# A change to a kernel

A Trainium2 kernel in raw Bass. Each change is traced through the code before it is run; then its result is given, and at the end why.

## The inputs

The reference program's inputs, by name, type and shape:

~~~text
x: float32 [32, 64, 256]
ctx_512: float32 [32, 1601, 64]
L0_xattn_Wq: float32 [256, 256]
L0_xattn_Wkv_expand: float32 [512, 64]
L0_xattn_Wout: float32 [256, 256]
L0_attn_Wq: float32 [256, 2048]
L0_attn_Wk: float32 [256, 512]
L0_attn_Wv: float32 [256, 512]
L0_attn_Wo: float32 [2048, 256]
L0_ffn_norm_w: float32 [256]
L0_ffn_w_gv: float32 [2048, 256]
L0_ffn_w_out: float32 [256, 1024]
~~~

## The kernel

This version passes the check below. Parts that the changes do not touch are left out, as marked.

~~~python
from contextlib import ExitStack
import numpy as np
import concourse.bass as bass
from concourse import mybir
F32 = mybir.dt.float32
F32R = mybir.dt.float32r
BF16 = mybir.dt.bfloat16
ALU = mybir.AluOpType
ACT = mybir.ActivationFunctionType
AX = mybir.AxisListType
ADD_ALL = bass.bass_isa.ReduceOp.add
P = 128
BATCH, SQ, D = 32, 64, 256
L = 64
ROWS = BATCH * SQ
TILES = ROWS // P
CT = 4
CHUNKS = TILES // CT
CR = CT * P
CB = CR // SQ
KD = D // P
XH, XD = 16, 16
OCT = 8
XV = XD + 1
AH, AG, AD = 16, 4, 128
PAIRS = AH // 2
GH = AH // AG
FH = 4 * D
FK = FH // P
EPS = 1e-5
QB = 127.0
ROUND = 1.5 * 2.0 ** 23
PIECE = 512
K_BANK = (0, 1, 3, 0)
V_BANK = (1, 3, 0, 1)
UN = 6
HN = 5
def build(nc, x, ctxT, x_wqT, x_wkT, x_wvT, x_woutT, a_wq, a_wk, a_wv, a_wo, f_norm, f_wgvT, f_woutT,
          c_ident, c_causal, c_cosq, c_cosk, out):
    es = ExitStack()
    with es:
        def sb(name, shape, dt=F32):
            return es.enter_context(nc.sbuf_tensor(name, shape, dt))
        def sem(name):
            return es.enter_context(nc.semaphore(name))
        xres = sb("xres", [P, TILES, D])
        ident = sb("ident", [P, P])
        ident_bf = sb("ident_bf", [P, P], BF16)
        causal = sb("causal", [P, SQ])
        cosq = sb("cosq", [P, SQ])
        cosk = sb("cosk", [P, SQ])
        power = sb("power", [P, 2 * CT])
        round_bias = sb("round_bias", [P, 1])
        bn = sb("bn", [P, CT, 6])
        mv_c = sb("mv_c", [P, CT, 2])
        carrier = sb("carrier", [P, 4 + CHUNKS])
        mv = sb("mv", [P, TILES, 2])
        veps = sb("veps", [P, 4, TILES])
        rstd = sb("rstd", [P, 4, TILES])
        hn = sb("hn", [P, CT, D])
        hT_hi = sb("hT_hi", [P, KD, CR], F32R)
        hT_lo = sb("hT_lo", [P, KD, CR], F32R)
        stage = sb("stage", [P, 2, PIECE])
# ... lines 64 to 69 left out
        wgv = sb("wgv", [P, KD, 2 * FH], BF16)
# ... lines 71 to 78 left out
        wscale = sb("wscale", [P, 2])
        winv = sb("winv", [P, 2])
        with ExitStack() as p1:
            def sb1(name, shape, dt=F32):
                return p1.enter_context(nc.sbuf_tensor(name, shape, dt))
# ... lines 84 to 95 left out
        with ExitStack() as p2:
            def sb2(name, shape, dt=F32):
                return p2.enter_context(nc.sbuf_tensor(name, shape, dt))
            kT = sb2("kT", [P, AG, CR])
            vpad = sb2("vpad", [P, 2, CT, AG * AD])
            oT_hi = sb2("oT_hi", [P, 2, GH, CR], F32R)
            oT_lo = sb2("oT_lo", [P, 2, GH, CR], F32R)
        with ExitStack() as p3:
            def sb3(name, shape, dt=F32):
                return p3.enter_context(nc.sbuf_tensor(name, shape, dt))
            norm_w = sb3("norm_w", [P, D])
            u_sb = sb3("u_sb", [P, 2, D])
            ur_sb = sb3("ur_sb", [P, 2, D])
            uq_sb = sb3("uq_sb", [P, 2, D], BF16)
            uT_sb = sb3("uT_sb", [P, 2, D], BF16)
            ln_sb = sb3("ln_sb", [P, 2, D])
            rowf = sb3("rowf", [P, 2, 8])
            silu = sb3("silu", [P, FH])
            hid = sb3("hid", [P, 2, FH])
            hidr = sb3("hidr", [P, 2, FH])
            hidq = sb3("hidq", [P, 2, FH], BF16)
            hidT = sb3("hidT", [P, 2, FH], BF16)
        psum = es.enter_context(nc.psum_tensor("psum", [P, 8, 512], F32))
        s_x = [sem(f"x_loaded{i}") for i in range(CHUNKS)]
# ... lines 120 to 123 left out
        s_pieceused = sem("piece_used")
        s_out = sem("output_stored")
        s_norm = sem("norm_weights_loaded")
# ... lines 127 to 139 left out
        s_rstd = sem("rstd_ready")
# ... lines 141 to 190 left out
        p2_ye = sem("p2_yT_in_sbuf")
        p2_yt = sem("p2_y_ready")
        p2_x = sem("p2_residual_updated")
        p3_u = sem("p3_row_steps")
        p3_t = sem("p3_rows_scaled")
        p3_q = sem("p3_rows_quantised")
        p3_qT = sem("p3_rows_transposed")
        p3_qe = sem("p3_rowsT_in_sbuf")
        p3_gv = sem("p3_gate_value_ready")
        p3_sg = sem("p3_silu_ready")
        p3_h = sem("p3_hidden_steps")
        p3_t2 = sem("p3_hidden_scaled")
        p3_q2 = sem("p3_hidden_quantised")
        p3_hT = sem("p3_hidden_transposed")
        p3_he = sem("p3_hiddenT_in_sbuf")
        p3_o = sem("p3_down_ready")
        p3_r = sem("p3_residual_steps")
        p3_y = sem("p3_output_ready")
# ... lines 209 to 212 left out
        s2_sb = sc_sb[:, 0, CR:2 * CR]
        yT_sb = sc_sb[:, 1, :].rearrange("p (c r) -> p c r", c=KD)
        pT2 = pT_sb[:, :, :].rearrange("p g (t n) -> p g t n", t=CT)
        def bank(i, n=1):
            return psum[:, i:i + n, :].rearrange("p b n -> p (b n)")
        def f32(ap):
            return ap.bitcast(F32)
        x_d = x.rearrange("(t p) c -> p t c", p=P)
        out_d = out.rearrange("(t p) c -> p t c", p=P)
        def k_on_p(w):
            return w.rearrange("(k p) n -> p k n", p=P)
        gv_flat = f_wgvT.rearrange("(p k) n -> p (k n)", p=P)
        fo_flat = f_woutT.rearrange("(p k) n -> p (k n)", p=P)
        wq_d, wk_d, wv_d, wo_d, gv_d, fo_d = (k_on_p(w) for w in (a_wq, a_wk, a_wv, a_wo, f_wgvT, f_woutT))
        def cols(dram, sbuf_list, k, n0):
            return dram[:, k, n0:n0 + PIECE], [t[:, k, n0:n0 + PIECE] for t in sbuf_list]
# ... lines 229 to 237 left out
        N_ATT, N_MLP = len(att_pieces), len(mlp_pieces)
        def transpose(dst, src, idn):
            return nc.tensor.matmul(dst, src, idn, start=True, stop=True, is_transpose=True)
        block = es.enter_context(nc.Block())
        @block.sync
        def _(sp):
            for c in range(CHUNKS):
                sp.dma_start(xres[:, c * CT:(c + 1) * CT, :],
                             x_d[:, c * CT:(c + 1) * CT, :]).then_inc(s_x[c], 16)
            def load_piece(i):
                if i >= 2:
                    sp.wait_ge(s_pieceused, i - 1)
                dst, src = stage[:, i % 2, :], (att_pieces + mlp_pieces)[i][0]
                if len(src.shape) == 3:
                    dst = dst.rearrange("p (k n) -> p k n", k=src.shape[1])
                sp.dma_start(dst, src).then_inc(s_piece[i % 2], 16)
            for c in range(CHUNKS):
                sp.wait_ge(p1_ke, c + 1)
                if c == 0:
                    sp.wait_ge(s_zero, 7)
                for h in range(OCT):
                    rows = slice(h * XD, (h + 1) * XD)
                    for m in range(KD):
                        sp.dma_start(kbd[rows, m, :, h, :],
                                     kraw[rows, m, :].rearrange("p (b k) -> p b k", b=CB)
                                     ).then_inc(p1_kbd, 16)
                for i in range(c * N_ATT // CHUNKS, (c + 1) * N_ATT // CHUNKS):
                    load_piece(i)
            for i in range(N_ATT, N_ATT + N_MLP):
                load_piece(i)
            sp.wait_ge(p2_x, TILES)
            sp.dma_start(norm_w[:, :], f_norm.to_broadcast([P, D])).then_inc(s_norm, 16)
            with sp.Fori(0, CHUNKS) as it:
                sp.wait_ge(p3_y, it * CT + CT)
                sp.dma_start(out_d[:, bass.ds(it * CT, CT), :],
                             xres[:, bass.ds(it * CT, CT), :]).then_inc(s_out, 16)
            sp.wait_ge(s_out, 16 * CHUNKS)
        @block.gpsimd
        def _(pool):
            pool.wait_ge(s_zero, 4)
            def inv_root(use, c, ready, n_uses=1):
                pool.wait_ge(s_mv, ready)
                sl = slice(c * CT, (c + 1) * CT)
                nc.gpsimd.tensor_tensor(rstd[:, use:use + n_uses, sl], veps[:, use:use + n_uses, sl],
                                        power[:, 0:n_uses * CT].rearrange("p (u t) -> p u t", u=n_uses),
                                        ALU.pow).then_inc(s_rstd, 1)
            def split(i):
                hi, lo = att_pieces[i][1]
                pool.wait_ge(s_piece[i % 2], 16 * (i // 2 + 1))
                nc.gpsimd.tensor_scalar(hi, stage[:, i % 2, :], 1.0, None, ALU.mult).then_inc(s_psplit, 1)
                pool.wait_ge(s_psplit, i + 1)
                nc.gpsimd.tensor_tensor(lo, stage[:, i % 2, :], f32(hi), ALU.subtract).then_inc(s_pieceused, 1)
            inv_root(0, 0, 1)
            for c in range(CHUNKS):
                for i in range(c * N_ATT // CHUNKS, (c + 1) * N_ATT // CHUNKS):
                    split(i)
                if c + 1 < CHUNKS:
                    inv_root(0, c + 1, 2 * c + 2)
                if c + 1 == CHUNKS:
                    pool.wait_ge(s_abs, 2 * CHUNKS)
                    nc.gpsimd.partition_all_reduce(wtot[:, :, :].rearrange("p w c -> p (w c)"),
                                                   wabs[:, :, :].rearrange("p w c -> p (w c)"),
                                                   P, ADD_ALL).then_inc(s_tot, 1)
                inv_root(1, c, min(2 * c + 3, 2 * CHUNKS))
            pool.wait_ge(s_scale, 1)
            for i, (src, (dst,), which) in enumerate(mlp_pieces):
                n, b = N_ATT + i, (N_ATT + i) % 2
                pool.wait_ge(s_piece[b], 16 * (n // 2 + 1))
                st = stage[:, b, :]
                nc.gpsimd.tensor_scalar(st, st, winv[:, which:which + 1], 1.0,
                                        ALU.mult, ALU.min).then_inc(s_pq, 1)
                pool.wait_ge(s_pq, 2 * i + 1)
                nc.gpsimd.tensor_scalar(st, st, -1.0, ROUND, ALU.max, ALU.add).then_inc(s_pq, 1)
                pool.wait_ge(s_pq, 2 * i + 2)
                nc.gpsimd.tensor_scalar(dst, st, -ROUND, None, ALU.add).then_inc(s_pieceused, 1)
            for c in range(CHUNKS):
                inv_root(2, c, 2 * CHUNKS + c + 1, n_uses=2)
            for t in range(TILES):
                i = t % 2
                pool.wait_ge(p3_u, UN * (t + 1))
                pool.wait_ge(s_rstd, 2 * CHUNKS + t // CT + 1)
                nc.gpsimd.tensor_scalar(ln_sb[:, i, :], xres[:, t, :], mv[:, t, 0:1], rstd[:, 2, t:t + 1],
                                        ALU.subtract, ALU.mult).then_inc(p3_r, 1)
                pool.wait_ge(p3_r, 2 * t + 1)
                nc.gpsimd.tensor_tensor(xres[:, t, :], xres[:, t, :], ln_sb[:, i, :],
                                        ALU.add).then_inc(p3_r, 1)
                pool.wait_ge(p3_t2, t + 1)
                if t >= 2:
                    pool.wait_ge(p3_hT, t - 1)
                nc.gpsimd.tensor_scalar(hidq[:, i, :], hidr[:, i, :], -ROUND, None,
                                        ALU.add).then_inc(p3_q2, 1)
        @block.scalar
        def _(act):
            for dst, src in ((ident, c_ident), (causal, c_causal), (cosq, c_cosq),
# ... lines 332 to 339 left out
            def load_ctx(c):
                act.dma_start(ctx_c[0:L, :], ctxT[:, bass.ds(c * CR, CR)]).then_inc(s_ctx, 16)
            def k_front(c):
                act.wait_ge(p1_k, c + 1)
                nc.scalar.copy(kraw[:, :, :], bank(0, 2)).then_inc(p1_ke, 1)
            def h_front(c):
                act.wait_ge(p1_hT, c + 1)
                nc.scalar.copy(hT_hi[:, :, :], bank(2, 2)).then_inc(p1_hi, 1)
            def q_front(c):
                act.wait_ge(p1_q, c + 1)
                nc.scalar.mul(qT_sb[:, :], bank(2, 2), XD ** -0.5).then_inc(p1_qe, 1)
            def phase_1(it, more):
                if more:
# ... lines 353 to 355 left out
                act.dma_start(kraw[:, :, :].rearrange("p k n -> p (k n)"),
                              gv_flat[:, bass.ds(it * 2 * PIECE, 2 * PIECE)]).then_inc(s_fpiece, 16)
                act.dma_start(fstage[:, :],
                              fo_flat[:, bass.ds(it * PIECE, PIECE)]).then_inc(s_fpiece, 16)
                def exp_scores(j):
                    act.wait_ge(p1_sh, it * CT + j + 1)
                    nc.scalar.activation(sc_sb[:, j % 2, :], sc_sb[:, j % 2, :],
                                         ACT.Exp).then_inc(p1_p, 1)
                def evacuate_probs(j):
                    act.wait_ge(p1_pT, it * CT + j + 1)
                    nc.scalar.copy(pT_sb[:, j % 2, :], bank(4, 2)).then_inc(p1_pe, 1)
                def evacuate_oT(j):
                    act.wait_ge(p1_oT, it * CT + j + 1)
                    nc.scalar.copy(xoT[:, :, :], psum[:, 7, D:2 * D]).then_inc(p1_oe, 1)
# ... lines 370 to 399 left out
            def h_front(c):
                act.wait_ge(p2_hT, c + 1)
                nc.scalar.copy(hT_hi[:, :, :], bank(0, 2)).then_inc(p2_hi, 1)
# ... lines 403 to 408 left out
            def phase_2(it, more):
                def softmax_and_probs(s):
                    act.wait_ge(p2_sh, it * PAIRS + s + 1)
                    nc.scalar.activation(s2_sb, s2_sb, ACT.Exp).then_inc(p2_e, 1)
                def evacuate_probs(s):
                    act.wait_ge(p2_pT, it * PAIRS + s + 1)
                    g, e = s // 2, s % 2
                    nc.scalar.copy(pT2[:, g % 2, :, e * P:(e + 1) * P],
                                   bank(2).rearrange("p (t n) -> p t n", t=CT)).then_inc(p2_pe, 1)
                def evacuate_o(g, t):
                    act.wait_ge(p2_o, (it * AG + g) * CT + t + 1)
                    nc.scalar.copy(oT_hi[:, g % 2, :, t * P:(t + 1) * P].rearrange("p h (b q) -> p h b q", b=2),
                                   bank(4 + t % 2).rearrange("p (b h q) -> p h b q", b=2, h=GH)
                                   ).then_inc(p2_oh, 1)
                def evacuate_scores(s):
                    act.wait_ge(p2_sT, it * PAIRS + s + 1)
                    nc.scalar.copy(sT_sb, bank(2)).then_inc(p2_se, 1)
                for s in range(PAIRS):
                    g = s // 2 - 1
                    if s >= 1:
                        softmax_and_probs(s - 1)
                    if s % 2 == 1 and g >= 0:
                        evacuate_o(g, 2)
                        evacuate_o(g, 3)
                    if s >= 1:
                        evacuate_probs(s - 1)
                    evacuate_scores(s)
                    if s % 2 == 0 and g >= 0:
                        evacuate_o(g, 0)
                        evacuate_o(g, 1)
                softmax_and_probs(PAIRS - 1)
                if more:
                    h_front(it + 1)
                evacuate_probs(PAIRS - 1)
                for t in range(CT):
                    evacuate_o(AG - 1, t)
                if more:
                    v_front(it + 1, 0)
                    v_front(it + 1, 1)
                act.wait_ge(p2_y, it + 1)
                nc.scalar.copy(yT_sb[:, :, :], bank(6, 2)).then_inc(p2_ye, 1)
                if more:
                    v_front(it + 1, 2)
                    v_front(it + 1, 3)
            act.wait_ge(p1_x, TILES)
            h_front(0)
            for j in range(CT):
# ... lines 456 to 458 left out
            phase_2(CHUNKS - 1, False)
            nc.scalar.preload_act_table(ACT.Silu)
            act.wait_ge(p2_x, TILES)
            with act.Fori(0, CHUNKS) as it:
                def scale_rows(j):
                    act.wait_ge(p3_u, (it * CT + j + 1) * UN)
                    nc.scalar.activation(ur_sb[:, j % 2, :], u_sb[:, j % 2, :], ACT.Identity,
                                         bias=round_bias[:, 0:1], scale=rowf[:, j % 2, 1:2]).then_inc(p3_t, 1)
                def evacuate_rowsT(j):
                    act.wait_ge(p3_qT, it * CT + j + 1)
                    nc.scalar.copy(uT_sb[:, j % 2, :], psum[:, 0, 0:P].bitcast(BF16)).then_inc(p3_qe, 1)
                def evacuate_hiddenT(j):
                    act.wait_ge(p3_hT, it * CT + j + 1)
                    nc.scalar.copy(hidT[:, j % 2, :], psum[:, 1, :].bitcast(BF16)).then_inc(p3_he, 1)
                for j in range(CT + 1):
                    if j == 0:
                        scale_rows(0)
                        evacuate_rowsT(0)
                    if j < CT:
                        act.wait_ge(p3_gv, it * CT + j + 1)
                        nc.scalar.activation(silu[:, :], bank(4, 2), ACT.Silu,
                                             scale=rowf[:, j % 2, 2:3]).then_inc(p3_sg, 1)
                    if j >= 1:
                        evacuate_hiddenT(j - 1)
                    if j + 1 < CT:
                        scale_rows(j + 1)
                        evacuate_rowsT(j + 1)
                    if j < CT:
                        act.wait_ge(p3_h, (it * CT + j + 1) * HN)
                        nc.scalar.activation(hidr[:, j % 2, :], hid[:, j % 2, :], ACT.Identity,
                                             bias=round_bias[:, 0:1], scale=rowf[:, j % 2, 5:6]
                                             ).then_inc(p3_t2, 1)
        @block.vector
        def _(dve):
            nc.vector.memset(xwk[:, :], 0.0).then_inc(s_zero, 1)
            nc.vector.memset(xwv[:, :], 0.0).then_inc(s_zero, 1)
            nc.vector.memset(ctx_c[:, :], 0.0).then_inc(s_zero, 1)
            nc.vector.memset(power[:, :], -0.5).then_inc(s_zero, 1)
            nc.vector.memset(round_bias[:, :], ROUND)
            nc.vector.memset(vbd[:, :, :, :, :], 0.0).then_inc(s_zero, 1)
            dve.wait_ge(s_zero, 5)
            nc.vector.memset(vbd[0:SQ, :, :, 0, XD:XV], 1.0)
            nc.vector.memset(vbd[SQ:P, :, :, 1, XD:XV], 1.0).then_inc(s_zero, 1)
            nc.vector.memset(kbd[:, :, :, :, :], 0.0).then_inc(s_zero, 1)
            dve.wait_ge(s_const, 16 * 4)
            nc.vector.tensor_copy(ident_bf[:, :], ident[:, :]).then_inc(s_set_dve, 1)
            dve.wait_ge(s_w1, 16 * 4)
            nc.vector.tensor_copy(xwq_hi[:, :, :], xwq_raw).then_inc(s_set_dve, 1)
            dve.wait_ge(s_set_dve, 2)
            nc.vector.tensor_tensor(xwq_lo[:, :, :], xwq_raw, f32(xwq_hi[:, :, :]),
                                    ALU.subtract).then_inc(s_set_dve, 1)
            def chunk_stats(use, first, n):
                for j in range(CT):
                    nc.vector.bn_stats(bn[:, j, :], xres[:, first + j, :]).then_inc(s_stat, 1)
                dve.wait_ge(s_stat, n * 2 * CT + CT)
                nc.vector.memset(carrier[:, 0:1], 0.0)
# ... lines 515 to 522 left out
                nc.vector.tensor_scalar(mv[:, bass.ds(first, CT), :], mv_c[:, :, :],
                                        1.0, None, ALU.mult).then_inc(s_mv, 1)
            def normalise(use, it, done):
                for j in range(CT):
                    nc.vector.tensor_scalar(hn[:, j, :], xres[:, it * CT + j, :],
                                            mv[:, it * CT + j, 0:1], rstd[:, use, bass.ds(it * CT + j, 1)],
                                            ALU.subtract, ALU.mult).then_inc(done, 1)
            def per_head(ap, n):
                return ap.unsqueeze(2).to_broadcast([P, ap.shape[1], n])
            def low_half(hi_ready, lo_ready, banks, c):
                dve.wait_ge(hi_ready, c + 1)
                nc.vector.tensor_tensor(hT_lo[:, :, :].rearrange("p k r -> p (k r)"), bank(banks, 2),
                                        f32(hT_hi[:, :, :]).rearrange("p k r -> p (k r)"),
                                        ALU.subtract).then_inc(lo_ready, 1)
            def v_front(c):
                dve.wait_ge(p1_v, c + 1)
# ... lines 539 to 566 left out
                def update_residual(j):
                    n = it * CT + j
                    dve.wait_ge(p1_y, n + 1)
                    nc.vector.tensor_tensor(xres[:, n, :], xres[:, n, :], psum[:, 7, 0:D],
                                            ALU.add).then_inc(p1_x, 1)
# ... lines 572 to 618 left out
            def per_batch(cos):
                return cos[:, :].unsqueeze(1).to_broadcast([P, CB, SQ])
            def k_front(c, g):
                dve.wait_ge(p2_k, c * AG + g + 1)
                nc.vector.tensor_tensor(kT[:, g, :].rearrange("p (b k) -> p b k", b=CB),
                                        bank(K_BANK[g]).rearrange("p (b k) -> p b k", b=CB),
                                        per_batch(cosk), ALU.mult).then_inc(p2_ke, 1)
            def phase_2(it, more):
# ... lines 627 to 649 left out
                    def rows(ap):
                        return ap[:, g % 2, :, t * P:(t + 1) * P].rearrange("p h (b q) -> p h b q", b=2)
# ... lines 652 to 654 left out
                for i in range(PAIRS):
# ... lines 656 to 666 left out
                    if more and i == PAIRS - 2:
                        dve.wait_ge(s_rstd, 2 * CHUNKS)
                        normalise(1, it + 1, p2_hn)
                softmax(PAIRS - 1)
# ... lines 671 to 683 left out
                for j in range(CT):
                    n = it * CT + j
                    nc.vector.tensor_tensor(xres[:, n, :], xres[:, n, :],
                                            psum[:, 2 + j // 2, (j % 2) * D:(j % 2 + 1) * D],
                                            ALU.add).then_inc(p2_x, 1)
                dve.wait_ge(p2_x, it * CT + CT)
                nc.vector.memset(carrier[:, 2:3], 0.0)
                chunk_stats(2, it * CT, it + 2 * CHUNKS)
            dve.wait_ge(s_rstd, 2 * CHUNKS)
            normalise(1, 0, p2_hn)
            low_half(p2_hi, p2_lo, 0, 0)
# ... lines 695 to 697 left out
                phase_2(it, True)
            phase_2(CHUNKS - 1, False)
            dve.wait_ge(s_norm, 16)
            with dve.Fori(0, CHUNKS) as it:
                dve.wait_ge(s_rstd, it + 2 * CHUNKS + 1)
                def row_factors(amax, scale, alpha, which, sem_, base):
                    dve.wait_ge(sem_, base)
                    nc.vector.tensor_scalar(amax, amax, 1e-5, 1.0 / QB, ALU.max, ALU.mult).then_inc(sem_, 1)
                    dve.wait_ge(sem_, base + 1)
                    nc.vector.reciprocal(scale, amax).then_inc(sem_, 1)
                    nc.vector.tensor_scalar(alpha, amax, wscale[:, which:which + 1], None,
                                            ALU.mult).then_inc(sem_, 1)
                def norm_rows(j):
                    n, i = it * CT + j, j % 2
                    nc.vector.tensor_scalar(u_sb[:, i, :], xres[:, n, :], mv[:, n, 0:1],
                                            rstd[:, 3, bass.ds(n, 1)], ALU.subtract, ALU.mult).then_inc(p3_u, 1)
                    dve.wait_ge(p3_u, n * UN + 1)
                    nc.vector.tensor_tensor(u_sb[:, i, :], u_sb[:, i, :], norm_w[:, :],
                                            ALU.mult).then_inc(p3_u, 1)
                    dve.wait_ge(p3_u, n * UN + 2)
                    nc.vector.tensor_reduce(rowf[:, i, 0:1], u_sb[:, i, :], AX.X, ALU.max,
                                            apply_absolute_value=True).then_inc(p3_u, 1)
                    row_factors(rowf[:, i, 0:1], rowf[:, i, 1:2], rowf[:, i, 2:3], 0, p3_u, n * UN + 3)
                def round_rows(j):
                    dve.wait_ge(p3_t, it * CT + j + 1)
                    nc.vector.tensor_scalar(uq_sb[:, j % 2, :], ur_sb[:, j % 2, :], -ROUND, None,
                                            ALU.add).then_inc(p3_q, 1)
                def hidden(j):
                    n, i = it * CT + j, j % 2
                    dve.wait_ge(p3_sg, n + 1)
                    nc.vector.scalar_tensor_tensor(hid[:, i, :], bank(2, 2), rowf[:, i, 2:3], silu[:, :],
                                                   ALU.mult, ALU.mult).then_inc(p3_h, 1)
                    dve.wait_ge(p3_h, n * HN + 1)
                    nc.vector.tensor_reduce(rowf[:, i, 4:5], hid[:, i, :], AX.X, ALU.max,
                                            apply_absolute_value=True).then_inc(p3_h, 1)
                    row_factors(rowf[:, i, 4:5], rowf[:, i, 5:6], rowf[:, i, 6:7], 1, p3_h, n * HN + 2)
                def finish(j):
                    n, i = it * CT + j, j % 2
                    dve.wait_ge(p3_o, n + 1)
                    dve.wait_ge(p3_r, 2 * n + 2)
                    nc.vector.scalar_tensor_tensor(xres[:, n, :], psum[:, 6, 0:D], rowf[:, i, 6:7],
                                                   xres[:, n, :], ALU.mult, ALU.add).then_inc(p3_y, 1)
                norm_rows(0)
                round_rows(0)
                for j in range(CT):
                    if j + 1 < CT:
                        norm_rows(j + 1)
                    hidden(j)
                    if j + 1 < CT:
                        round_rows(j + 1)
                    if j >= 1:
                        finish(j - 1)
                finish(CT - 1)
        @block.tensor
        def _(pe):
            def three_passes(dst, w_hi, w_lo, m_hi, m_lo, k, nk=KD):
                nc.tensor.matmul(dst, w_hi, m_hi, start=k == 0, stop=False)
                nc.tensor.matmul(dst, w_lo, m_hi, start=False, stop=False)
                return nc.tensor.matmul(dst, w_hi, m_lo, start=False, stop=k == nk - 1)
# ... lines 757 to 889 left out
            def phase_2(it, more):
# ... lines 891 to 1010 left out
                last.then_inc(p2_yt, 1)
            pe.wait_ge(s_pieceused, N_ATT)
            pe.wait_ge(s_set_dve, 4)
            pe.wait_ge(p1_x, TILES)
            transpose_rows(0, 0, p2_hn, p2_hT)
            pe.wait_ge(p2_lo, 1)
# ... lines 1017 to 1030 left out
                phase_2(it, True)
            phase_2(CHUNKS - 1, False)
            pe.wait_ge(s_pieceused, N_ATT + N_MLP)
            with pe.Fori(0, CHUNKS) as it:
                def transpose_rows_q(j):
                    pe.wait_ge(p3_q, it * CT + j + 1)
                    for k in range(KD):
                        last = transpose(psum[:, 0, k * P // 2:(k + 1) * P // 2].bitcast(BF16),
                                         uq_sb[:, j % 2, k * P:(k + 1) * P], ident_bf[:, :])
                    last.then_inc(p3_qT, 1)
                def gate_value(j):
                    pe.wait_ge(p3_qe, it * CT + j + 1)
                    if j >= 1:
                        pe.wait_ge(p3_sg, it * CT + j)
                        pe.wait_ge(p3_h, (it * CT + j - 1) * HN + 1)
                    for c in (2, 3, 0, 1):
                        for k in range(KD):
                            last = nc.tensor.matmul(bank(2 + c), uT_sb[:, j % 2, k * P:(k + 1) * P],
                                                    wgv[:, k, c * 512:(c + 1) * 512],
                                                    start=k == 0, stop=k == KD - 1)
                    last.then_inc(p3_gv, 1)
                def transpose_hidden(j):
                    pe.wait_ge(p3_q2, it * CT + j + 1)
                    for k in range(FK):
                        last = transpose(psum[:, 1, k * P // 2:(k + 1) * P // 2].bitcast(BF16),
                                         hidq[:, j % 2, k * P:(k + 1) * P], ident_bf[:, :])
                    last.then_inc(p3_hT, 1)
                def down(j):
                    pe.wait_ge(p3_he, it * CT + j + 1)
                    if j >= 1:
                        pe.wait_ge(p3_y, it * CT + j)
                    for k in range(FK):
                        last = nc.tensor.matmul(psum[:, 6, 0:D], hidT[:, j % 2, k * P:(k + 1) * P],
                                                wdown[:, k, :], start=k == 0, stop=k == FK - 1)
                    last.then_inc(p3_o, 1)
                transpose_rows_q(0)
                for j in range(CT):
                    gate_value(j)
                    if j >= 1:
                        transpose_hidden(j - 1)
                    if j + 1 < CT:
                        transpose_rows_q(j + 1)
                    if j >= 1:
                        down(j - 1)
                transpose_hidden(CT - 1)
                down(CT - 1)
def _constants():
    f32 = np.float32
    keys, parts = np.arange(SQ), np.arange(P)
    causal = np.where(keys[None, :] <= (parts % SQ)[:, None], f32(0), np.finfo(f32).min).astype(f32)
    inv = (f32(1.0) / f32(10000.0) ** (np.arange(0, AD, 2, dtype=f32) / f32(AD))).astype(f32)
    freqs = keys.astype(f32)[None, :] * np.concatenate([inv, inv])[:, None]
    cos = np.cos(freqs).astype(f32)
    return {"c_ident": np.eye(P, dtype=f32), "c_causal": causal, "c_cosq": cos,
            "c_cosk": (cos * f32(2.0 * AD ** -0.5)).astype(f32)}
def kernel(x, ctx_512, L0_xattn_Wq, L0_xattn_Wkv_expand, L0_xattn_Wout, L0_attn_Wq, L0_attn_Wk, L0_attn_Wv,
# ... lines 1087 to 1108 left out
    args = [nc.dram_tensor(k, v.shape, F32, kind="ExternalInput").ap() for k, v in arrays.items()]
    out = nc.dram_tensor("out", (ROWS, D), F32, kind="ExternalOutput").ap()
# ... lines 1111 to 1114 left out
~~~

## The check

Each version is built for the chip and then run in the instruction-level simulator with its race detector on. The run must end, and the outputs must be finite and agree with the reference within bounds. A version can fail by a data race, a semaphore race, a deadlock, NaN or inf, wrong values, a read of memory that it has not written, or a refusal by the build. The simulator fills memory that was never written with NaN and refuses most reads of bytes that still belong to an earlier tile.

## Change 1, to the kernel above

~~~diff
--- before.py
+++ after.py
@@ -27,14 +27,16 @@
 GH = AH // AG
 FH = 4 * D
 FK = FH // P
+HALF = FH // 2
 EPS = 1e-5
 QB = 127.0
+H0_MAX, H1_MAX, STEP, INV, WORTH = 0, 1, 2, 4, 6
 ROUND = 1.5 * 2.0 ** 23
 PIECE = 512
 K_BANK = (0, 1, 3, 0)
 V_BANK = (1, 3, 0, 1)
-UN = 6
-HN = 5
+U = 4
+FACTORS = 3
 def build(nc, x, ctxT, x_wqT, x_wkT, x_wvT, x_woutT, a_wq, a_wk, a_wv, a_wo, f_norm, f_wgvT, f_woutT,
           c_ident, c_causal, c_cosq, c_cosk, out):
     es = ExitStack()
@@ -51,6 +53,7 @@
         cosk = sb("cosk", [P, SQ])
         power = sb("power", [P, 2 * CT])
         round_bias = sb("round_bias", [P, 1])
+        unround_bias = sb("unround_bias", [P, 1])
         bn = sb("bn", [P, CT, 6])
         mv_c = sb("mv_c", [P, CT, 2])
         carrier = sb("carrier", [P, 4 + CHUNKS])
@@ -100,20 +103,15 @@
             vpad = sb2("vpad", [P, 2, CT, AG * AD])
             oT_hi = sb2("oT_hi", [P, 2, GH, CR], F32R)
             oT_lo = sb2("oT_lo", [P, 2, GH, CR], F32R)
+            norm_w = sb2("norm_w", [P, D])
+            uT_sb = sb2("uT_sb", [P, 2, D], BF16)
+            rowf = sb2("rowf", [P, U, 8])
         with ExitStack() as p3:
             def sb3(name, shape, dt=F32):
                 return p3.enter_context(nc.sbuf_tensor(name, shape, dt))
-            norm_w = sb3("norm_w", [P, D])
-            u_sb = sb3("u_sb", [P, 2, D])
-            ur_sb = sb3("ur_sb", [P, 2, D])
-            uq_sb = sb3("uq_sb", [P, 2, D], BF16)
-            uT_sb = sb3("uT_sb", [P, 2, D], BF16)
-            ln_sb = sb3("ln_sb", [P, 2, D])
-            rowf = sb3("rowf", [P, 2, 8])
-            silu = sb3("silu", [P, FH])
+            silu = sb3("silu", [P, 2, HALF])
             hid = sb3("hid", [P, 2, FH])
             hidr = sb3("hidr", [P, 2, FH])
-            hidq = sb3("hidq", [P, 2, FH], BF16)
             hidT = sb3("hidT", [P, 2, FH], BF16)
         psum = es.enter_context(nc.psum_tensor("psum", [P, 8, 512], F32))
         s_x = [sem(f"x_loaded{i}") for i in range(CHUNKS)]
@@ -191,16 +189,19 @@
         p2_ye = sem("p2_yT_in_sbuf")
         p2_yt = sem("p2_y_ready")
         p2_x = sem("p2_residual_updated")
-        p3_u = sem("p3_row_steps")
-        p3_t = sem("p3_rows_scaled")
-        p3_q = sem("p3_rows_quantised")
+        p3_n = sem("p3_rows_centred")
+        p3_u = sem("p3_rows_weighted")
+        p3_um = sem("p3_rows_max_ready")
+        p3_f = sem("p3_factor_steps")
+        p3_t = sem("p3_rows_rounded")
         p3_qT = sem("p3_rows_transposed")
         p3_qe = sem("p3_rowsT_in_sbuf")
         p3_gv = sem("p3_gate_value_ready")
         p3_sg = sem("p3_silu_ready")
-        p3_h = sem("p3_hidden_steps")
-        p3_t2 = sem("p3_hidden_scaled")
-        p3_q2 = sem("p3_hidden_quantised")
+        p3_h = sem("p3_hidden_ready")
+        p3_hm = sem("p3_hidden_max_ready")
+        p3_mm = sem("p3_hidden_max_joined")
+        p3_t2 = sem("p3_hidden_rounded")
         p3_hT = sem("p3_hidden_transposed")
         p3_he = sem("p3_hiddenT_in_sbuf")
         p3_o = sem("p3_down_ready")
@@ -213,12 +214,20 @@
         s2_sb = sc_sb[:, 0, CR:2 * CR]
         yT_sb = sc_sb[:, 1, :].rearrange("p (c r) -> p c r", c=KD)
         pT2 = pT_sb[:, :, :].rearrange("p g (t n) -> p g t n", t=CT)
+        u_sb = hn
+        ur_sb = stage[:, 0, :].rearrange("p (i d) -> p i d", i=2)
+        ln_sb = stage[:, 1, :].rearrange("p (i d) -> p i d", i=2)
         def bank(i, n=1):
             return psum[:, i:i + n, :].rearrange("p b n -> p (b n)")
         def f32(ap):
             return ap.bitcast(F32)
         x_d = x.rearrange("(t p) c -> p t c", p=P)
         out_d = out.rearrange("(t p) c -> p t c", p=P)
+        def steps(c):
+            peeled = isinstance(c, int)
+            return range(-3 if peeled and c == 0 else 0, CT + 2 if peeled and c == CHUNKS - 1 else CT)
+        def has(c, o):
+            return not isinstance(c, int) or 0 <= c * CT + o < TILES
         def k_on_p(w):
             return w.rearrange("(k p) n -> p k n", p=P)
         gv_flat = f_wgvT.rearrange("(p k) n -> p (k n)", p=P)
@@ -312,20 +321,17 @@
                 nc.gpsimd.tensor_scalar(dst, st, -ROUND, None, ALU.add).then_inc(s_pieceused, 1)
             for c in range(CHUNKS):
                 inv_root(2, c, 2 * CHUNKS + c + 1, n_uses=2)
+            pool.wait_ge(s_norm, 16)
             for t in range(TILES):
                 i = t % 2
-                pool.wait_ge(p3_u, UN * (t + 1))
-                pool.wait_ge(s_rstd, 2 * CHUNKS + t // CT + 1)
+                pool.wait_ge(p3_n, t + 1)
+                nc.gpsimd.tensor_tensor(u_sb[:, t % U, :], u_sb[:, t % U, :], norm_w[:, :],
+                                        ALU.mult).then_inc(p3_u, 1)
                 nc.gpsimd.tensor_scalar(ln_sb[:, i, :], xres[:, t, :], mv[:, t, 0:1], rstd[:, 2, t:t + 1],
                                         ALU.subtract, ALU.mult).then_inc(p3_r, 1)
                 pool.wait_ge(p3_r, 2 * t + 1)
                 nc.gpsimd.tensor_tensor(xres[:, t, :], xres[:, t, :], ln_sb[:, i, :],
                                         ALU.add).then_inc(p3_r, 1)
-                pool.wait_ge(p3_t2, t + 1)
-                if t >= 2:
-                    pool.wait_ge(p3_hT, t - 1)
-                nc.gpsimd.tensor_scalar(hidq[:, i, :], hidr[:, i, :], -ROUND, None,
-                                        ALU.add).then_inc(p3_q2, 1)
         @block.scalar
         def _(act):
             for dst, src in ((ident, c_ident), (causal, c_causal), (cosq, c_cosq),
@@ -459,35 +465,65 @@
             phase_2(CHUNKS - 1, False)
             nc.scalar.preload_act_table(ACT.Silu)
             act.wait_ge(p2_x, TILES)
-            with act.Fori(0, CHUNKS) as it:
-                def scale_rows(j):
-                    act.wait_ge(p3_u, (it * CT + j + 1) * UN)
-                    nc.scalar.activation(ur_sb[:, j % 2, :], u_sb[:, j % 2, :], ACT.Identity,
-                                         bias=round_bias[:, 0:1], scale=rowf[:, j % 2, 1:2]).then_inc(p3_t, 1)
-                def evacuate_rowsT(j):
-                    act.wait_ge(p3_qT, it * CT + j + 1)
-                    nc.scalar.copy(uT_sb[:, j % 2, :], psum[:, 0, 0:P].bitcast(BF16)).then_inc(p3_qe, 1)
-                def evacuate_hiddenT(j):
-                    act.wait_ge(p3_hT, it * CT + j + 1)
-                    nc.scalar.copy(hidT[:, j % 2, :], psum[:, 1, :].bitcast(BF16)).then_inc(p3_he, 1)
-                for j in range(CT + 1):
-                    if j == 0:
-                        scale_rows(0)
-                        evacuate_rowsT(0)
-                    if j < CT:
-                        act.wait_ge(p3_gv, it * CT + j + 1)
-                        nc.scalar.activation(silu[:, :], bank(4, 2), ACT.Silu,
-                                             scale=rowf[:, j % 2, 2:3]).then_inc(p3_sg, 1)
-                    if j >= 1:
+            act.wait_ge(s_pieceused, N_ATT + N_MLP)
+            def phase_3(c):
+                def round_rows(o):
+                    t = c * CT + o
+                    act.wait_ge(p3_f, FACTORS * t + 2)
+                    if has(c, o - 2):
+                        act.wait_ge(p3_qT, t - 1)
+                    nc.scalar.activation(ur_sb[:, o % 2, :], u_sb[:, o % U, :], ACT.Identity,
+                                         bias=round_bias[:, 0:1],
+                                         scale=rowf[:, (o - 2) % U, INV:INV + 1]).then_inc(p3_t, 1)
+                def evacuate_rowsT(o):
+                    t = c * CT + o
+                    act.wait_ge(p3_qT, t + 1)
+                    if has(c, o - 2):
+                        act.wait_ge(p3_gv, 2 * t - 2)
+                    nc.scalar.activation(uT_sb[:, o % 2, :], psum[:, 6, 0:D], ACT.Identity,
+                                         bias=unround_bias[:, 0:1]).then_inc(p3_qe, 1)
+                def gate(o, h):
+                    t = c * CT + o
+                    act.wait_ge(p3_gv, 2 * t + h + 1)
+                    if h == 0:
+                        act.wait_ge(p3_f, FACTORS * t + 3)
+                    if has(c, o - 1):
+                        act.wait_ge(p3_h, 2 * t + h - 1)
+                    nc.scalar.activation(silu[:, h, :], bank(2 * h), ACT.Silu,
+                                         scale=rowf[:, (o - 2) % U, WORTH:WORTH + 1]).then_inc(p3_sg, 1)
+                def round_hidden(o):
+                    t = c * CT + o
+                    act.wait_ge(p3_f, FACTORS * t + 2 * FACTORS + 2)
+                    if has(c, o - 2):
+                        act.wait_ge(p3_hT, t - 1)
+                    i = o % 2
+                    nc.scalar.activation(hidr[:, i, :], hid[:, i, :], ACT.Identity,
+                                         bias=round_bias[:, 0:1],
+                                         scale=rowf[:, o % U, INV + 1:INV + 2]).then_inc(p3_t2, 1)
+                def evacuate_hiddenT(o):
+                    t = c * CT + o
+                    act.wait_ge(p3_hT, t + 1)
+                    if has(c, o - 2):
+                        act.wait_ge(p3_o, t - 1)
+                    nc.scalar.activation(hidT[:, o % 2, :], bank(4, 2), ACT.Identity,
+                                         bias=unround_bias[:, 0:1]).then_inc(p3_he, 1)
+                for j in steps(c):
+                    if has(c, j - 1):
+                        round_hidden(j - 1)
+                    if has(c, j):
+                        gate(j, 0)
+                    if has(c, j + 1):
+                        round_rows(j + 1)
+                    if has(c, j):
+                        gate(j, 1)
+                    if has(c, j + 1):
+                        evacuate_rowsT(j + 1)
+                    if has(c, j - 1):
                         evacuate_hiddenT(j - 1)
-                    if j + 1 < CT:
-                        scale_rows(j + 1)
-                        evacuate_rowsT(j + 1)
-                    if j < CT:
-                        act.wait_ge(p3_h, (it * CT + j + 1) * HN)
-                        nc.scalar.activation(hidr[:, j % 2, :], hid[:, j % 2, :], ACT.Identity,
-                                             bias=round_bias[:, 0:1], scale=rowf[:, j % 2, 5:6]
-                                             ).then_inc(p3_t2, 1)
+            phase_3(0)
+            with act.Fori(1, CHUNKS - 1) as it:
+                phase_3(it)
+            phase_3(CHUNKS - 1)
         @block.vector
         def _(dve):
             nc.vector.memset(xwk[:, :], 0.0).then_inc(s_zero, 1)
@@ -495,6 +531,7 @@
             nc.vector.memset(ctx_c[:, :], 0.0).then_inc(s_zero, 1)
             nc.vector.memset(power[:, :], -0.5).then_inc(s_zero, 1)
             nc.vector.memset(round_bias[:, :], ROUND)
+            nc.vector.memset(unround_bias[:, :], -ROUND)
             nc.vector.memset(vbd[:, :, :, :, :], 0.0).then_inc(s_zero, 1)
             dve.wait_ge(s_zero, 5)
             nc.vector.memset(vbd[0:SQ, :, :, 0, XD:XV], 1.0)
@@ -698,56 +735,78 @@
                 phase_2(it, True)
             phase_2(CHUNKS - 1, False)
             dve.wait_ge(s_norm, 16)
-            with dve.Fori(0, CHUNKS) as it:
-                dve.wait_ge(s_rstd, it + 2 * CHUNKS + 1)
-                def row_factors(amax, scale, alpha, which, sem_, base):
-                    dve.wait_ge(sem_, base)
-                    nc.vector.tensor_scalar(amax, amax, 1e-5, 1.0 / QB, ALU.max, ALU.mult).then_inc(sem_, 1)
-                    dve.wait_ge(sem_, base + 1)
-                    nc.vector.reciprocal(scale, amax).then_inc(sem_, 1)
-                    nc.vector.tensor_scalar(alpha, amax, wscale[:, which:which + 1], None,
-                                            ALU.mult).then_inc(sem_, 1)
-                def norm_rows(j):
-                    n, i = it * CT + j, j % 2
-                    nc.vector.tensor_scalar(u_sb[:, i, :], xres[:, n, :], mv[:, n, 0:1],
-                                            rstd[:, 3, bass.ds(n, 1)], ALU.subtract, ALU.mult).then_inc(p3_u, 1)
-                    dve.wait_ge(p3_u, n * UN + 1)
-                    nc.vector.tensor_tensor(u_sb[:, i, :], u_sb[:, i, :], norm_w[:, :],
-                                            ALU.mult).then_inc(p3_u, 1)
-                    dve.wait_ge(p3_u, n * UN + 2)
-                    nc.vector.tensor_reduce(rowf[:, i, 0:1], u_sb[:, i, :], AX.X, ALU.max,
-                                            apply_absolute_value=True).then_inc(p3_u, 1)
-                    row_factors(rowf[:, i, 0:1], rowf[:, i, 1:2], rowf[:, i, 2:3], 0, p3_u, n * UN + 3)
-                def round_rows(j):
-                    dve.wait_ge(p3_t, it * CT + j + 1)
-                    nc.vector.tensor_scalar(uq_sb[:, j % 2, :], ur_sb[:, j % 2, :], -ROUND, None,
-                                            ALU.add).then_inc(p3_q, 1)
-                def hidden(j):
-                    n, i = it * CT + j, j % 2
-                    dve.wait_ge(p3_sg, n + 1)
-                    nc.vector.scalar_tensor_tensor(hid[:, i, :], bank(2, 2), rowf[:, i, 2:3], silu[:, :],
-                                                   ALU.mult, ALU.mult).then_inc(p3_h, 1)
-                    dve.wait_ge(p3_h, n * HN + 1)
-                    nc.vector.tensor_reduce(rowf[:, i, 4:5], hid[:, i, :], AX.X, ALU.max,
-                                            apply_absolute_value=True).then_inc(p3_h, 1)
-                    row_factors(rowf[:, i, 4:5], rowf[:, i, 5:6], rowf[:, i, 6:7], 1, p3_h, n * HN + 2)
-                def finish(j):
-                    n, i = it * CT + j, j % 2
-                    dve.wait_ge(p3_o, n + 1)
-                    dve.wait_ge(p3_r, 2 * n + 2)
-                    nc.vector.scalar_tensor_tensor(xres[:, n, :], psum[:, 6, 0:D], rowf[:, i, 6:7],
-                                                   xres[:, n, :], ALU.mult, ALU.add).then_inc(p3_y, 1)
-                norm_rows(0)
-                round_rows(0)
-                for j in range(CT):
-                    if j + 1 < CT:
-                        norm_rows(j + 1)
-                    hidden(j)
-                    if j + 1 < CT:
-                        round_rows(j + 1)
-                    if j >= 1:
-                        finish(j - 1)
-                finish(CT - 1)
+            def phase_3(c):
+                def centre_rows(o):
+                    t = c * CT + o
+                    dve.wait_ge(s_rstd, c + o // CT + 2 * CHUNKS + 1)
+                    if has(c, o - U):
+                        dve.wait_ge(p3_t, t - U + 1)
+                    nc.vector.tensor_scalar(u_sb[:, o % U, :], xres[:, t, :], mv[:, t, 0:1],
+                                            rstd[:, 3, bass.ds(t, 1)], ALU.subtract,
+                                            ALU.mult).then_inc(p3_n, 1)
+                def rows_max(o):
+                    t = c * CT + o
+                    dve.wait_ge(p3_u, t + 1)
+                    nc.vector.tensor_reduce(rowf[:, (o - 2) % U, STEP:STEP + 1], u_sb[:, o % U, :],
+                                            AX.X, ALU.max, apply_absolute_value=True).then_inc(p3_um, 1)
+                def hidden(o, h):
+                    t = c * CT + o
+                    dve.wait_ge(p3_sg, 2 * t + h + 1)
+                    if h == 0:
+                        dve.wait_ge(p3_f, FACTORS * t + 3)
+                    hs = slice(h * HALF, (h + 1) * HALF)
+                    nc.vector.scalar_tensor_tensor(hid[:, o % 2, hs], bank(2 * h + 1),
+                                                   rowf[:, (o - 2) % U, WORTH:WORTH + 1],
+                                                   silu[:, h, :], ALU.mult, ALU.mult).then_inc(p3_h, 1)
+                def hidden_max(o, h):
+                    t = c * CT + o
+                    dve.wait_ge(p3_h, 2 * t + h + 1)
+                    nc.vector.tensor_reduce(rowf[:, o % U, H0_MAX + h:H0_MAX + h + 1],
+                                            hid[:, o % 2, h * HALF:(h + 1) * HALF],
+                                            AX.X, ALU.max, apply_absolute_value=True).then_inc(p3_hm, 1)
+                def finish(o):
+                    t = c * CT + o
+                    dve.wait_ge(p3_o, t + 1)
+                    dve.wait_ge(p3_r, 2 * t + 2)
+                    nc.vector.scalar_tensor_tensor(xres[:, t, :], psum[:, 7, 0:D],
+                                                   rowf[:, o % U, WORTH + 1:WORTH + 2],
+                                                   xres[:, t, :], ALU.mult, ALU.add).then_inc(p3_y, 1)
+                for j in steps(c):
+                    n, f = c * CT + j, rowf[:, j % U, :]
+                    rows, hid_rows = has(c, j + 2), has(c, j)
+                    if hid_rows:
+                        hidden(j, 0)
+                        hidden_max(j, 0)
+                    if rows:
+                        rows_max(j + 2)
+                    if hid_rows:
+                        hidden(j, 1)
+                        hidden_max(j, 1)
+                    if has(c, j + 3):
+                        centre_rows(j + 3)
+                    if hid_rows:
+                        dve.wait_ge(p3_hm, 2 * n + 2)
+                        nc.vector.tensor_tensor(f[:, STEP + 1:STEP + 2], f[:, H0_MAX:H0_MAX + 1],
+                                                f[:, H1_MAX:H1_MAX + 1], ALU.max).then_inc(p3_mm, 1)
+                    if has(c, j - 2):
+                        finish(j - 2)
+                    if not (rows or hid_rows):
+                        continue
+                    a, b = (0 if rows else 1), (2 if hid_rows else 1)
+                    if rows:
+                        dve.wait_ge(p3_um, n + 3)
+                    if hid_rows:
+                        dve.wait_ge(p3_mm, n + 1)
+                    nc.vector.tensor_scalar(f[:, STEP + a:STEP + b], f[:, STEP + a:STEP + b], 1e-5, 1.0 / QB,
+                                            ALU.max, ALU.mult).then_inc(p3_f, 1)
+                    dve.wait_ge(p3_f, FACTORS * n + 2 * FACTORS + 1)
+                    nc.vector.reciprocal(f[:, INV + a:INV + b], f[:, STEP + a:STEP + b]).then_inc(p3_f, 1)
+                    nc.vector.tensor_tensor(f[:, WORTH + a:WORTH + b], f[:, STEP + a:STEP + b],
+                                            wscale[:, a:b], ALU.mult).then_inc(p3_f, 1)
+            phase_3(0)
+            with dve.Fori(1, CHUNKS - 1) as it:
+                phase_3(it)
+            phase_3(CHUNKS - 1)
         @block.tensor
         def _(pe):
             def three_passes(dst, w_hi, w_lo, m_hi, m_lo, k, nk=KD):
@@ -1031,49 +1090,62 @@
                 phase_2(it, True)
             phase_2(CHUNKS - 1, False)
             pe.wait_ge(s_pieceused, N_ATT + N_MLP)
-            with pe.Fori(0, CHUNKS) as it:
-                def transpose_rows_q(j):
-                    pe.wait_ge(p3_q, it * CT + j + 1)
+            def phase_3(c):
+                def transpose_rounded_rows(o):
+                    t = c * CT + o
+                    pe.wait_ge(p3_t, t + 1)
+                    if has(c, o - 1):
+                        pe.wait_ge(p3_qe, t)
                     for k in range(KD):
-                        last = transpose(psum[:, 0, k * P // 2:(k + 1) * P // 2].bitcast(BF16),
-                                         uq_sb[:, j % 2, k * P:(k + 1) * P], ident_bf[:, :])
+                        last = transpose(psum[:, 6, k * P:(k + 1) * P],
+                                         ur_sb[:, o % 2, k * P:(k + 1) * P], ident[:, :])
                     last.then_inc(p3_qT, 1)
-                def gate_value(j):
-                    pe.wait_ge(p3_qe, it * CT + j + 1)
-                    if j >= 1:
-                        pe.wait_ge(p3_sg, it * CT + j)
-                        pe.wait_ge(p3_h, (it * CT + j - 1) * HN + 1)
-                    for c in (2, 3, 0, 1):
+                def gate_value(o, h):
+                    t = c * CT + o
+                    if h == 0:
+                        pe.wait_ge(p3_qe, t + 1)
+                    if has(c, o - 1):
+                        pe.wait_ge(p3_h, 2 * t + h - 1)
+                    for b, c0 in ((2 * h, FH), (2 * h + 1, 0)):
+                        c0 += h * HALF
                         for k in range(KD):
-                            last = nc.tensor.matmul(bank(2 + c), uT_sb[:, j % 2, k * P:(k + 1) * P],
-                                                    wgv[:, k, c * 512:(c + 1) * 512],
+                            last = nc.tensor.matmul(bank(b), uT_sb[:, o % 2, k * P:(k + 1) * P],
+                                                    wgv[:, k, c0:c0 + HALF],
                                                     start=k == 0, stop=k == KD - 1)
                     last.then_inc(p3_gv, 1)
-                def transpose_hidden(j):
-                    pe.wait_ge(p3_q2, it * CT + j + 1)
+                def transpose_hidden(o):
+                    t = c * CT + o
+                    pe.wait_ge(p3_t2, t + 1)
+                    if has(c, o - 1):
+                        pe.wait_ge(p3_he, t)
                     for k in range(FK):
-                        last = transpose(psum[:, 1, k * P // 2:(k + 1) * P // 2].bitcast(BF16),
-                                         hidq[:, j % 2, k * P:(k + 1) * P], ident_bf[:, :])
+                        last = transpose(psum[:, 4 + k // 4, (k % 4) * P:(k % 4 + 1) * P],
+                                         hidr[:, o % 2, k * P:(k + 1) * P], ident[:, :])
                     last.then_inc(p3_hT, 1)
-                def down(j):
-                    pe.wait_ge(p3_he, it * CT + j + 1)
-                    if j >= 1:
-                        pe.wait_ge(p3_y, it * CT + j)
+                def down(o):
+                    t = c * CT + o
+                    pe.wait_ge(p3_he, t + 1)
+                    if has(c, o - 1):
+                        pe.wait_ge(p3_y, t)
                     for k in range(FK):
-                        last = nc.tensor.matmul(psum[:, 6, 0:D], hidT[:, j % 2, k * P:(k + 1) * P],
+                        last = nc.tensor.matmul(psum[:, 7, 0:D], hidT[:, o % 2, k * P:(k + 1) * P],
                                                 wdown[:, k, :], start=k == 0, stop=k == FK - 1)
                     last.then_inc(p3_o, 1)
-                transpose_rows_q(0)
-                for j in range(CT):
-                    gate_value(j)
-                    if j >= 1:
+                for j in steps(c):
+                    if has(c, j):
+                        gate_value(j, 0)
+                    if has(c, j - 2):
+                        down(j - 2)
+                    if has(c, j):
+                        gate_value(j, 1)
+                    if has(c, j + 1):
+                        transpose_rounded_rows(j + 1)
+                    if has(c, j - 1):
                         transpose_hidden(j - 1)
-                    if j + 1 < CT:
-                        transpose_rows_q(j + 1)
-                    if j >= 1:
-                        down(j - 1)
-                transpose_hidden(CT - 1)
-                down(CT - 1)
+            phase_3(0)
+            with pe.Fori(1, CHUNKS - 1) as it:
+                phase_3(it)
+            phase_3(CHUNKS - 1)
 def _constants():
     f32 = np.float32
     keys, parts = np.arange(SQ), np.arange(P)
~~~

### Trace

1. Diff in order.
 - Constants: HALF=512, column names of `rowf` (maxima 0 and 1, STEP 2-3, INV 4-5, WORTH 6-7), U=4, FACTORS=3.
 - `unround_bias` [P,1] is new.
 - `norm_w`, `uT_sb`, `rowf` [P,4,8] move to the p2 scope. p3 keeps `silu` [P,2,512], `hid`, `hidr`, `hidT`.
 - Semaphores: `p3_n`, `p3_um`, `p3_f`, `p3_hm`, `p3_mm` are new; `p3_q`, `p3_q2` go; others change meaning.
 - `u_sb` aliases `hn`; `ur_sb` and `ln_sb` alias the halves of `stage`.
 - GpSimd: multiplies by `norm_w`, loses the hidden rounding.
 - ScalarE, VectorE, TensorE: a software pipeline over tiles, peeled first and last chunks, `Fori(1, CHUNKS - 1)` between. PSUM: banks 0-3 gate/value, 4-5 hidden transpose, 6 row transpose, 7 down.

2. Do the moved buffers collide? p2 holds kT 8 KiB, vpad 16, oT_hi 16, oT_lo 16, so `norm_w` starts 56 KiB into the scope. p3 holds 4+8+8+4 = 24 KiB, over kT and vpad only. `norm_w` is loaded after `sp.wait_ge(p2_x, TILES)`; `uT_sb` is written after `act.wait_ge(p2_x, TILES)`; `rowf` is written by VectorE after phase 2. p2 grows about 2.1 KiB; p1's sizes are left out, so no total can be formed. Three more semaphores net.

3. Are `stage` and `hn` free? `ur_sb` is written by ScalarE after `act.wait_ge(s_pieceused, N_ATT + N_MLP)`, the last use of every piece. `ln_sb` is written by GpSimd itself after its piece loop, and each piece's DMA was waited on through `s_piece`. For `hn`, phase 2's last transposes precede the p2_x steps VectorE has already performed. `ur_sb` and `hn` are closed by those waits; `ln_sb` is closed by `pool.wait_ge(p3_n, t + 1)`, whose count follows VectorE's `s_rstd` wait on a pow that GpSimd issues after its piece loop.

4. Trip counts. `steps(0)` is -3..3, middle chunks 0..3, `steps(3)` 0..5, so tile step n runs -3..17. At n=-3 only `centre_rows(0)` runs. Factors run at n=-2..15, three increments each: at n the base is 3(n+2). n=-2: the wait `FACTORS * n + 2 * FACTORS + 1` is 1, right. n=5: 22, and 7 earlier steps gave 21, right. n=14, 15: rows absent, still three increments. Total 54. A register `it` makes `has` true; at it=2, j=3 it reaches tile 14, within 16.

5. Do the readers name the right count and slot? Row tile t is factored at n=t-2, slot (t-2)%4: reciprocal at 3t+2 (`round_rows` waits on it), worth at 3t+3 (`gate`, `hidden`). Hidden tile t is factored at n=t: reciprocal at 3t+8, the wait of `round_hidden`. Since c*CT is a multiple of 4, o%U equals t%U, and -2%4=2 agrees with the row reader of tile 0. Column 0 of `wscale` goes to rows and 1 to hidden, as before.

6. `finish` reads WORTH+1 with no wait on `p3_f`. Could it be stale? For t up to 14, step t+1's own wait of 3t+10 exceeds the needed 3t+9. For t=15 steps 16 and 17 `continue` before any such wait, and `round_hidden(15)` only proves 53, not 54. But `finish(15)` waits `p3_o` 16, `down(15)` waits `p3_y` 15, which is completion of `finish(14)`, a later VectorE instruction than the worth write. The Trainium skill states VectorE's queue is strict FIFO, and also warns that program order alone does not protect a read directly after a write; here a completion of an intervening operation is awaited. It closes, narrowly.

7. `rowf` reuse after four steps: column 4 of slot n%4 held tile n-2, read by `round_rows(n-2)`; VectorE at n has waited for `gate(n,0)`, which ScalarE issues much later, and `p3_sg` is its completion. Column 7's old reader `finish(n-4)` is VectorE's own, and before the overwrite VectorE waits for `p3_hm` 2n+2, an increment of its own issued after that reader. In-step reads wait `p3_um` n+3, `p3_hm` 2n+2, `p3_mm` n+1; each is incremented by one engine only.

8. `u_sb`: centre(t) increments `p3_n`, GpSimd waits t+1, multiplies, increments `p3_u`; `rows_max` waits t+1. Slot reuse waits `p3_t` t-3, that is rounding of tile t-4. The removed `s_rstd` wait on GpSimd: is its `rstd[:, 2]` still ordered? `p3_n` t+1 follows VectorE's `s_rstd` of chunk+9, so the pow result has completed. `xres[:, t]` is rewritten only after centring, and `finish` waits `p3_r` 2t+2. `norm_w` is covered by `pool.wait_ge(s_norm, 16)`.

9. PSUM. gate_value(t,h) overwrites banks 2h and 2h+1; the wait 2t+h-1 is `hidden(t-1,h)`, which itself followed the silu of that half. Bank 6: PE waits `p3_qe` t. Banks 4-5: `p3_he` t. Bank 7: `p3_y` t. First uses follow `p3_t`≥1, itself after ScalarE's p2_x wait, so phase 2's readers of banks 2, 3, 6, 7 are done. Columns: bank 2h gets FH+h·512 (gate), bank 2h+1 gets h·512 (value), matching the old c=2,3 and c=0,1.

10. SBUF double buffers. `ur_sb`: `p3_qT` t-1. `uT_sb`: `p3_gv` 2t-2, the second half of t-2. `silu` half h: `p3_h` 2t+h-1. `hidr`: `p3_hT` t-1. `hidT`: `p3_o` t-1. `hid`: `round_hidden(t-2)` is issued ahead of `gate(t-1,0)` on ScalarE and `hidden(t)` follows `gate(t)`'s completion. All hold.

11. Arithmetic: transposes now carry ROUND+q in fp32, source, identity and destination all fp32. PE transposes write the input dtype uncast, as the Trainium skill's PSUM page says. ScalarE's fp32 bias of -ROUND leaves an integer of at most 127, exact in bf16. `unround_bias` is memset without an increment, but later VectorE increments, from which ScalarE's waits descend, follow it.

12. Deadlock? n=0: PE gate_value(0,0) needs `p3_qe` 1; ScalarE gave it at n=-1 after PE's transpose of tile 0. VectorE hidden(0) needs gate(0), which needs `p3_f` 3 from n=-2. n=1: `round_hidden(0)` needs 8, VectorE's n=0 gives up to 9. n=2: VectorE's `finish(0)` needs `down(0)`, which PE issues after gate_value(2,0), needing `p3_qe` 3 and `p3_h` 3, both from n=1; `down(0)` needs `p3_he` 1 from ScalarE's n=1. n=16: PE transposes hidden 15; n=17: down(15), finish(15). Every wait points to an earlier step or an earlier place in the same one; 16 increments of `p3_y` satisfy the output DMA.

13. Weighing: no fault followed. The riskiest new access is `finish(15)`'s read of `rowf` column 7, closed by `pe.wait_ge(p3_y, t)` in `down`; next is `ur_sb` over `stage`, closed by the `s_pieceused` wait. A residual doubt lies in the unseen p1 sizes and left-out phase 2 lines. The forecast is a pass.

Verdict before the run: it passes the check (chance of passing: 85 in 100).

### Result

The version passed the check.

## Why change 1 passed

A near version failed with a data race:

~~~text
RaceCondition: Single-core race (core 0)
READ(rowf) without proper synchronization with prior op WRITE(rowf) which is DVE instruction #636, but this READ is only synchronized with DVE instructions through #635.
Prior Instruction I-2271 : DVE TensorTensor out=[dt.float32@rowf_set+22:[[32, 128], [1, 1]]] in=[dt.float32@rowf_set+18:[[32, 128], [1, 1]], dt.float32@wscale_set:[[2, 128], [1, 1]]] op=AluOpType.mult  update:S[p3_factor_steps]++1
[cut]
~~~

From that version to this one:

~~~diff
--- before.py
+++ after.py
@@ -486,4 +486,6 @@
                     t = c * CT + o
                     act.wait_ge(p3_gv, 2 * t + h + 1)
+                    if h == 0:
+                        act.wait_ge(p3_f, FACTORS * t + 3)
                     if has(c, o - 1):
                         act.wait_ge(p3_h, 2 * t + h - 1)
~~~

The place most easily broken is `gate(0, 0)`, ScalarE's first read of the WORTH column. Step n=-2 writes tile 0's factors with three `p3_f` increments: the scaled maximum, the reciprocal, then the product with `wscale`. Before that gate, ScalarE's only `p3_f` wait is in `round_rows(0)`, `FACTORS * t + 2`, which is 2. The chain through `p3_t`, `p3_qT`, `p3_qe` and `p3_gv` starts from that rounding and proves no more. The line `act.wait_ge(p3_f, FACTORS * t + 3)` asks for the third.

The near version lacks it. Its message names DVE #636, the TensorTensor writing `rowf_set+22`, which is slot 2, column 6: tile 0's WORTH. The read is covered only through #635, likely the reciprocal. The reader is cut off; `gate(0, 0)` is likely, since the differing lines stand there. Later tiles are covered anyway: `round_hidden(t - 1)` comes first on ScalarE and waits for 3t+5, above 3t+3.

The code and message decide: a wait does not by itself cover an increment later than those it counts. The earlier kernel waited for all `UN` = 6 steps in `scale_rows`, the WORTH product included. A chip run without the line is not run.

The trace in hindsight. The deciding step is 5: it places the WORTH product at 3t+3 and names `gate` and `hidden` as its readers, the very count the near version lacks. It does not test what would cover the read without that wait, and step 13 ranks `finish(15)` as riskiest instead. Step 3 on `hn` rests partly on the left-out `transpose_rows` and `phase_2` lines, and step 2 on unseen p1 sizes. The result settles both for the build and simulator only.

To carry over. When one producer's factors come out in several counted increments and a pipeline is restructured, check that each reader on another engine waits for the increment of the factor it reads, above all on the first tile, where no other wait of its engine covers it.
